# A change to a kernel

A Trainium2 kernel in raw Bass for eight cores. Each change is traced through the code before it is run; then its result is given, and at the end why.

## The inputs

From the reference program:

~~~python
kernel_name = 'mk_conv_preact_d2_conv_nchw256_b1e158'
_drawn_inputs = setup_inputs
def setup_inputs(seed: int = 0):
    np.random.seed(seed)
    _w = jnp.asarray
    def _rec_inputs():
        import jax
        import jax.numpy as jnp
        _gk = jax.random.key(seed)
        x = -0.000125 + 0.9999 * jax.random.normal(jax.random.fold_in(_gk, 1), (8, 256, 128, 128), jnp.float32)
        return x
    x = _rec_inputs()
    def _L0_conv_setup():
        import jax, jax.numpy as jnp
        import numpy as np
        HEADS = 4
        DIM_HEAD = 32
        EPS = 1e-05
        key = jax.random.key(seed)
        ks = jax.random.split(key, 4)
        B, dim, H, W = (8, 256, 128, 128)
        hidden = HEADS * DIM_HEAD
        x = jax.random.normal(ks[0], (B, dim, H, W), dtype=jnp.float32)
        qkv_w = jax.random.normal(ks[1], (3 * hidden, dim), dtype=jnp.float32) * (1.0 / np.sqrt(dim))
        conv_w = jax.random.normal(ks[2], (dim, hidden), dtype=jnp.float32) * (1.0 / np.sqrt(hidden))
        conv_b = jax.random.normal(ks[3], (dim,), dtype=jnp.float32) * 0.01
        gamma = jnp.ones((dim,), dtype=jnp.float32)
        beta = jnp.zeros((dim,), dtype=jnp.float32)
        return {'x': x, 'qkv_w': qkv_w, 'conv_w': conv_w, 'conv_b': conv_b, 'gamma': gamma, 'beta': beta}
    _L0_conv_all = _L0_conv_setup()
    _L0_conv_in = {k: v for k, v in _L0_conv_all.items() if k in ('qkv_w', 'conv_w', 'conv_b', 'gamma', 'beta', )}
    del _L0_conv_all
    def _L1_conv_setup():
        import jax, jax.numpy as jnp
        import numpy as np
        key = jax.random.key(seed)
        k1, k2, k3, k4 = jax.random.split(key, 4)
        B, C, O, H, W = (32, 256, 256, 56, 56)
        HID = max(C // 16, 8)
        x = jax.random.normal(k1, (B, C, H, W), dtype=jnp.float32)
        w_conv = jax.random.normal(k2, (O, C, 1, 1), dtype=jnp.float32) / np.sqrt(C)
        w_se1 = jax.random.normal(k3, (HID, C), dtype=jnp.float32) / np.sqrt(C)
        w_se_out = jax.random.normal(k4, (O * C, HID), dtype=jnp.float32) / np.sqrt(HID)
        return {'x': x, 'w_conv': w_conv, 'w_se1': w_se1, 'w_se_out': w_se_out}
    _L1_conv_all = _L1_conv_setup()
    _L1_conv_in = {k: v for k, v in _L1_conv_all.items() if k in ('w_conv', 'w_se1', 'w_se_out', )}
    del _L1_conv_all
    return {
        "x": x,
        "L0_conv_qkv_w": _L0_conv_in["qkv_w"],
        "L0_conv_conv_w": _L0_conv_in["conv_w"],
        "L0_conv_conv_b": _L0_conv_in["conv_b"],
        "L0_conv_gamma": _L0_conv_in["gamma"],
        "L0_conv_beta": _L0_conv_in["beta"],
        "L1_conv_w_conv": _L1_conv_in["w_conv"],
        "L1_conv_w_se1": _L1_conv_in["w_se1"],
        "L1_conv_w_se_out": _L1_conv_in["w_se_out"],
    }
def setup_inputs(seed=0):
    import zlib
    import numpy as np
    out = dict(_drawn_inputs(seed))
    spreads = {'L0_conv_gamma': (1.0, 0.6), 'L0_conv_beta': (0.0, 0.1)}
    factors = {'L0_conv_qkv_w': 8.0, 'L0_conv_conv_w': 8.0, 'L0_conv_conv_b': 8.0}
    for name, (base, spread) in spreads.items():
        noise = np.random.default_rng([zlib.crc32(name.encode()), seed]).standard_normal(out[name].shape)
        drawn = base * np.exp(spread * noise) if base else spread * noise
        out[name] = jnp.asarray(drawn.astype(out[name].dtype))
    for name, factor in factors.items():
        out[name] = (out[name] * factor).astype(out[name].dtype)
    return out
~~~

## The kernel

This version passes the check below. Parts that the changes do not touch are left out, as marked.

~~~python
import concourse.bass as bass
from concourse import mybir
from contextlib import ExitStack
F32 = mybir.dt.float32
F32R = mybir.dt.float32r
BF16 = mybir.dt.bfloat16
ALU = mybir.AluOpType
ACT = mybir.ActivationFunctionType
AXX = mybir.AxisListType.X
P = 128
HEADS, DH = 4, 32
HID = HEADS * DH
GC = 8
# ... lines 14 to 19 stand in the diff
    NCH = x.shape[0]
    NH = x.shape[2]
    N = NCH * T
    C = NH * P
    J = se1_t.shape[2]
    S1C = C + 2
    JS = P // J
# ... lines 27 to 31 left out
    with ctx:
        def sb(name, shape, dtype=F32):
            return ctx.enter_context(nc.sbuf_tensor(name, shape, dtype))
        def sem(name):
            return ctx.enter_context(nc.semaphore(name))
        x_sb = sb("x_sb", [P, NCH, NH, T])
        ident = sb("ident", [P, P])
        ones = sb("ones", [P, 2 * NT])
        spots = sb("spots", [P, P])
        group = sb("group", [P, P])
        headmask = sb("headmask", [P, P])
        wide = sb("wide", [P, NH * 3 * HID + NH * P])
        wT = wide[:, 0:NH * 3 * HID].rearrange("p (h o) -> p h o", h=NH)
        sT = wide[:, NH * 3 * HID:].rearrange("p (h c) -> p h c", h=NH)
        WB = wT[:, :, 0:C]
        wqk = sb("wqk", [P, 2, NH, 2 * HID], F32R)
        MThl = wqk[:, :, :, :].rearrange("p s h o -> p (s h o)")[:, 0:2 * C].rearrange("p (s c) -> p s c", s=2)
        convT = sb("convT", [P, C])
        w1T = sb("w1T", [P, NH, C])
        se1T = sb("se1T", [P, NH, J])
        vecs = sb("vecs", [P, 3, NH])
# ... lines 53 to 58 stand in the diff
        qc = work[:, 6 * T:8 * T].rearrange("p (u n) -> p u n", u=2)
        e_hl = sb("e_hl", [P, NT, 2, P], F32R)
        WS = e_hl[:, :, :, :].rearrange("p t s c -> p (t s c)").rearrange("p (s h o) -> p s h o", s=2, h=NH)
        xhl = sb("xhl", [P, 2, 2, NH, T], F32R)
        qhl = sb("qhl", [P, 2, 2 * T], F32R)
        qhl_tok = qhl[:, :, :].rearrange("p u (t s c) -> p u t s c", t=NT, s=2)
# ... lines 65 to 74 stand in the diff
        alpha = sb("alpha", [P, 2])
        acc = sb("acc", [P, S1C])
        k_sum = sb("k_sum", [P, 1])
# ... lines 78 to 84 stand in the diff
        gram_q = sb("gram_q", [P, HID])
        mu = sb("mu", [P, 2])
        bn = sb("bn", [P, NH, NCH, 6])
        mv = sb("mv", [P, 2, NH, 2])
        meanx = sb("meanx", [P, NH])
        MOST = NCH - 10
        SIDE = [MOST + 2 * n for n in range(3)]
        side_mean, side_sq, side_dev, side_dd, side_d = (ctxm[:, n * len(SIDE):(n + 1) * len(SIDE)] for n in range(5))
        side_shift = ctxm[:, 32:34]
        MORE = MOST / (NCH - MOST)
        sm = sb("sm", [P, 22, NH])
        (DEV, SVAR, RR, NB, DELTA, D2, VB, RS, A, TT, CC, SQS, AD, MEAN1, VAR1, DEV1, S1, R1,
         VEC, DD, NM, MR) = (sm[:, n, :] for n in range(22))
# ... lines 98 to 103 stand in the diff
        DV, NADSQ, ADSQ, DEVSQ, MEANX = NM, SVAR, D2, DEV, VAR1
        hid = convT[:, 0:4]
        sq_all = convT[:, 4:4 + NH * PAIRS].rearrange("p (n h) -> p h n", h=NH)
        sq_cols = [convT[:, 4 + NH * n:4 + NH * (n + 1)] for n in range(PAIRS)]
        sq_half = convT[:, 4 + NH * PAIRS:5 + NH * PAIRS]
# ... lines 109 to 115 stand in the diff
        raw_slots = [work[:, 2 * w * T:2 * (w + 1) * T].rearrange("p (c n) -> p c n", c=2) for w in (3, 0, 1)]
        raw_slots = [xt[:, 0, :].rearrange("p (c n) -> p c n", c=2), raw_slots[0],
                     xt[:, 1, :].rearrange("p (c n) -> p c n", c=2)] + raw_slots[1:]
        raw_slot = [n % 5 for n in range(PAIRS)]
        raw_use = [raw_slot[:n + 1].count(raw_slot[n]) for n in range(PAIRS)]
# ... lines 121 to 127 stand in the diff
        x1_first = xt_flat[:, 0:4 * T].rearrange("p (s h n) -> p s h n", s=2, h=NH)
        PS = ctx.enter_context(nc.psum_tensor("PS", [P, 8, T], F32))
        ps_k = [PS[:, 0, :], PS[:, 7, :]]
        ps_qc, ps_qt, ps_eT, ps_qT = PS[:, 1, :], PS[:, 2, :], PS[:, 3, :], PS[:, 4, :]
# ... lines 132 to 138 stand in the diff
        ps_gvar1 = PS[:, 1, 0:NH]
        def final(n, o, cols):
# ... lines 141 to 148 stand in the diff
        se_bounced, se_in = sem("se_bounced"), [sem(f"se_in{h}") for h in range(NH)]
        pool_step, consts = sem("pool_step"), sem("consts")
# ... lines 151 to 158 stand in the diff
        k_ps, negmax_ready, ek_ready, alpha_ready = (sem(n) for n in ("k_ps", "negmax_ready", "ek_ready", "alpha_ready"))
        eT_ps, eh_ready, el_ready, S_ps, acc_done = (sem(n) for n in ("eT_ps", "eh_ready", "el_ready", "S_ps", "acc_done"))
        xth_ready, xtl_ready = sem("xth_ready"), sem("xtl_ready")
        qc_ps, qc_sb, qt_ps, q_shift = (sem(n) for n in ("qc_ps", "qc_sb", "qt_ps", "q_shift"))
        q_exp, q_inv, qn_ready, qh_ready, ql_ready = (sem(n) for n in ("q_exp", "q_inv", "qn_ready", "qh_ready", "ql_ready"))
        qT_ps, qT_sb, gram_ps = sem("qT_ps"), sem("qT_sb"), sem("gram_ps")
        q_st = [sem(f"q_st{u}") for u in range(2)]
        sT_ps, sT_act, sT_dve, ctx_ps, ctxm_ready, mt_ps = (
            sem(n) for n in ("sT_ps", "sT_act", "sT_dve", "ctx_ps", "ctxm_ready", "mt_ps"))
        mth_ready, mtl_ready, mt_ready = (sem(n) for n in ("mth_ready", "mtl_ready", "mt_ready"))
        gram_ready, mu_ready, gm_ps, ymean_ps, pz_ready, yvar_ps, yvar_ready, a_ready = (
# ... lines 170 to 175 left out
        se1r_ready, hidden_ps, hidden_exp, weights_ready = (sem(n) for n in ("se1r_ready", "hidden_ps", "hidden_exp", "weights_ready"))
        wb_ps, wb_ready, wsh_ready, ws_ready, const_ps = (
            sem(n) for n in ("wb_ps", "wb_ready", "wsh_ready", "ws_ready", "const_ps"))
        x1f_ready, x1h_ready, x1l_pool, x1l_dve, x1_used = (sem(n) for n in ("x1f_ready", "x1h_ready", "x1l_pool", "x1l_dve", "x1_used"))
        stored = sem("stored")
# ... lines 181 to 183 left out
        LAST = ((0, slice(0, T)), (1, slice(0, T // 2)), (1, slice(T // 2, T)))
        block = ctx.enter_context(nc.Block())
        def mix_high_ready(engine, n):
            engine.wait_ge(q_in[raw_slot[n]], 16 * raw_use[n])
# ... lines 188 to 198 stand in the diff
                sp.dma_start(x_sb[:, c:c + size, :, :].rearrange("p c h n -> p c (h n)"),
                             x[c:c + size].rearrange("c p h n -> p c (h n)")).then_inc(x_in[n], 16)
                if n == 1:
                    sp.dma_start(wT[:, :, :], qkv_t).then_inc(wqk_in, 16)
            for h in range(NH):
                sp.dma_start(x_sb[:, NCH - 1, h, :], x[NCH - 1, :, h, :]).then_inc(x_last[h], 16)
# ... lines 205 to 212 left out
            def load_queries(n):
                if n >= 5:
                    sp.wait_ge(mixl_ready, n - 4)
                sp.dma_start(q_raw[n], q_dram[2 * n:2 * n + 2].rearrange("c p n -> p c n"))\
                  .then_inc(q_in[raw_slot[n]], 16)
            def load_se(h, k):
                js = slice(k * (J // SE_PIECES), (k + 1) * (J // SE_PIECES))
                dst = se_0 if h == 0 else xt[:, :, :].rearrange("p u c -> p (u c)").rearrange("p (j o) -> p j o", j=J // 2)
# ... lines 221 to 230 left out
            sp.dma_start(se_dram, se_w[1][:, 0:J // 2, :]).then_inc(se_bounced, 16)
# ... lines 232 to 236 left out
            for u in range(2):
                sp.wait_ge(q_st[u], 16 * (NCH // 2 - 2))
            sp.wait_ge(xtl_ready, NCH - 1)
# ... lines 240 to 251 stand in the diff
            for u in range(2):
                sp.wait_ge(q_st[u], 16 * (NCH // 2))
            sp.wait_ge(se_bounced, 16)
            sp.wait_ge(qc_ps, NCH)
            for n in range(5, PAIRS):
                load_queries(n)
                if n == 8:
                    sp.dma_start(se_1[0], se_dram).then_inc(se_in[1], 16)
# ... lines 260 to 272 left out
        def _(pool):
# ... lines 274 to 302 left out
            step(gp.tensor_tensor(side_dev, side_mean, bn[:, 1, 0, 1:2].to_broadcast([P, len(SIDE)]), ALU.subtract))
            step(gp.tensor_tensor(side_dd, side_dev, side_dev, ALU.mult))
            step(gp.tensor_scalar(side_d, side_dd, T / 2.0, None, ALU.mult))
            step(gp.tensor_tensor(halves[:, :, :, 2], side_sq[:, :, None].to_broadcast([P, len(SIDE), 4]),
                                  side_d[:, :, None].to_broadcast([P, len(SIDE), 4]), ALU.subtract))
            step(gp.tensor_copy(halves[:, :, :, 1], side_mean[:, :, None].to_broadcast([P, len(SIDE), 4])))
# ... lines 309 to 319 stand in the diff
                q4 = q_sb[:, u, :, :].rearrange("p (t e) d -> p t e d", e=HEADS)
                gp.tensor_tensor(q4, q4, qinv[:, u, :].rearrange("p (t e) -> p t e", e=HEADS)[:, :, :, None]
                                 .to_broadcast([P, NT, HEADS, DH]), ALU.mult).then_inc(qn_ready, 1)
            def low_q(g):
                pool.wait_ge(qh_ready, g + 1)
                gp.tensor_tensor(qhl_tok[:, g % 2, :, 1, :], q_tok[:, g % 2, :, :], qhl_tok[:, g % 2, :, 0, :].bitcast(F32),
                                 ALU.subtract).then_inc(ql_ready, 1)
            low_tokens(0)
            for g in range(NCH - 2):
# ... lines 329 to 339 stand in the diff
            def mix_low(n):
                if n < 3:
                    pool.wait_ge(mixh_act, n + 1)
                elif n % 2 == 0:
# ... lines 344 to 346 left out
                gp.tensor_tensor(q_pairs[n][:, :, 1, :], q_raw[n],
                                 q_pairs[n][:, :, 0, :].bitcast(F32), ALU.subtract).then_inc(mixl_ready, 1)
# ... lines 349 to 362 left out
            step(gp.tensor_tensor(CC, TT, A, ALU.mult))
            step(gp.tensor_tensor(CC, CC, vecs[:, 2, :], ALU.add))
            gp.tensor_tensor(MEAN1, CC, MEANX, ALU.add).then_inc(mean1_ready, 1)
            pool.wait_ge(se1_in, 16)
            gp.tensor_copy(se1R[:, :, :].rearrange("p h (j i) -> p (h j) i", i=JS),
                           se1T[:, :, :].rearrange("p h j -> p (h j)")[:, :, None].to_broadcast([P, NH * J, JS])).then_inc(se1r_ready, 1)
            pool.wait_ge(ring_full, NH * (PAIRS - 2))
# ... lines 370 to 379 stand in the diff
                low(1, h)
            for n in range(2, NCH):
                low(n, 0)
        @block.scalar
        def _(act):
# ... lines 385 to 391 stand in the diff
                    act.wait_ge(qc_ps, g - 1)
                sc.activation(xhl[:, g % 2, 0, :, :], x_sb[:, g, :, :], ACT.Copy).then_inc(xh_ready, 1)
            act.wait_ge(x_in[0], 16)
            for g in range(2):
                high(g)
            act.wait_ge(shift_ready, 1)
            for n, c in enumerate(SIDE):
# ... lines 399 to 405 left out
                sc.activation(side_out[:, 2 * n + 1, :, :], x_sb[:, c:c + 2, 1, :], ACT.Square, scale=-0.5,
                              bias=side_shift[:, 0:1], accum_out=side_sq[:, n:n + 1]).then_inc(side_sums, 1)
# ... lines 408 to 412 left out
            for w in (1, 0):
                cols = slice(w * HID, (w + 1) * HID)
                for h in range(NH):
                    sc.activation(wqk[:, 0, h, cols], wT[:, h, cols], ACT.Copy, scale=RR[:, h:h + 1]).then_inc(wh_ready, 1)
            def exp_k(g):
                u = g % 2
                act.wait_ge(negmax_ready, g + 1)
                if g >= 2:
                    act.wait_ge(eT_ps, g - 1)
                sc.activation(e_k[:, u, :], ps_k[u], ACT.Exp, bias=shifts[:, (g + 1) % 3, 0:1],
                              accum_out=k_sum[:, :] if g == NCH - 1 else None).then_inc(ek_ready, 1)
            def rescale(g):
                u = g % 2
                if g >= 2:
                    act.wait_ge(acc_done, g - 1)
                sc.activation(alpha[:, u:u + 1], shifts[:, g % 3, 0:1], ACT.Exp, scale=-1.0,
# ... lines 429 to 446 stand in the diff
                    act.wait_ge(qt_ps, g - 1)
                sc.activation(qc[:, g % 2, :], ps_qc, ACT.Identity, bias=qbias[:, 0:1]).then_inc(qc_sb, 1)
            def exp_q(g):
                act.wait_ge(q_shift, g + 1)
                sc.activation(q_sb[:, g % 2, :, :], q_sb[:, g % 2, :, :], ACT.Exp).then_inc(q_exp, 1)
            def high_q(g):
                act.wait_ge(qn_ready, g + 1)
                if g >= 2:
                    act.wait_ge(gram_ps, g - 1)
                sc.activation(qhl_tok[:, g % 2, :, 0, :], q_tok[:, g % 2, :, :], ACT.Copy).then_inc(qh_ready, 1)
            def copy_qT(g):
                act.wait_ge(qT_ps, g + 1)
                if g >= 2:
                    act.wait_ge(q_st[g % 2], 16 * (g // 2))
                sc.activation(qT[:, g % 2, :], ps_qT, ACT.Copy, accum_out=qs[:, g:g + 1]).then_inc(qT_sb, 1)
# ... lines 462 to 464 left out
            for g in range(NCH - 1):
                if g >= 1:
                    copy_eT(g - 1)
                if g >= 2:
                    high_q(g - 2)
                    exp_q(g - 1)
                    copy_qT(g - 2)
                exp_k(g)
                if g == 0:
# ... lines 474 to 507 stand in the diff
            sc.activation(RS, VB, ACT.Ln).then_inc(ylog_ready, 1)
            act.wait_ge(ylog_ready, 1)
            sc.activation(RS, RS, ACT.Exp, scale=-0.5).then_inc(ypow_ready, 1)
            def squares(n, h):
# ... lines 512 to 514 left out
                sc.activation(scratch[h], x_sb[:, 2 * n:2 * n + 2, h, :], ACT.Square,
                              scale=float(N) ** -0.5, bias=NB[:, h:h + 1], accum_out=sq_cols[n][:, h:h + 1]).then_inc(sq_done, 1)
# ... lines 517 to 524 left out
            for c, col in enumerate((sq_cols[PAIRS - 1][:, 1:2], sq_half)):
                act.wait_ge(ring_used, NH * PAIRS + c)
                sc.activation(scratch[1][:, c, :], x_sb[:, NCH - 2 + c, 1, :], ACT.Square,
                              scale=float(N) ** -0.5, bias=NB[:, 1:2], accum_out=col).then_inc(sq_done, 1)
# ... lines 529 to 531 left out
            sc.activation(R1, S1, ACT.Exp, scale=-0.5).then_inc(r1_ready, 1)
            act.wait_ge(r1_ready, 1)
            def high_mixed(n):
                for h in range(NH):
                    if n == 1:
                        act.wait_ge(ring_full, MIXED)
                    elif n == 2:
                        act.wait_ge(wb_ps, NH)
                    elif h == 0:
# ... lines 541 to 550 stand in the diff
            for n in range(2, NCH):
                high_mixed(n)
        @block.tensor
        def _(pe):
            mm = nc.tensor.matmul
            transpose = nc.tensor.transpose
            pe.wait_ge(consts, 1)
            def warm(n, dst=ps_k[0]):
                for _ in range(n):
                    mm(dst[:, 0:P], ident[:, :], ident[:, :], start=True, stop=True)
# ... lines 561 to 594 left out
            def tokens_of(dst, src):
                for t in range(NT):
                    last = transpose(dst[:, t * P:(t + 1) * P], src[:, t * P:(t + 1) * P], ident[:, :])
                return last
            def transpose_k(g):
                pe.wait_ge(ek_ready, g + 1)
                if g >= 1:
                    pe.wait_ge(el_ready, g)
                tokens_of(ps_eT, e_k[:, g % 2, :]).then_inc(eT_ps, 1)
# ... lines 604 to 608 left out
            def transpose_back(g):
                pe.wait_ge(qn_ready, g + 1)
                if g >= 1:
                    pe.wait_ge(qT_sb, g)
                for t in range(NT):
                    last = transpose(ps_qT[:, t * P:(t + 1) * P], q_tok[:, g % 2, t, :], ident[:, :])
                last.then_inc(qT_ps, 1)
            def product_S(g):
                pe.wait_ge(el_ready, g + 1)
# ... lines 618 to 641 stand in the diff
                if g >= 2:
                    transpose_k(g - 1)
                product_k(g)
                if g == 0:
                    pe.wait_ge(mr_ready, 1)
                    for h in range(NH):
                        ins = mm(ps_qbias, wT[:, h, 0:HID], MR[:, h:h + 1], start=(h == 0), stop=(h == NH - 1))
                    ins.then_inc(qbias_ps, 1)
                if g >= 2:
                    transpose_back(g - 2)
                if g == 1:
# ... lines 653 to 695 stand in the diff
                    if n >= 2:
                        pe.wait_ge(ring_used, NH * (n - 2) + h + 1)
                    for c in range(2):
                        for m, (a, b) in enumerate(PARTS):
                            last = mm(mix_ring[n % 2 * NH + h][:, c, :], MThl[:, a, h * P:(h + 1) * P],
                                      q_pairs[n][:, c, b, :], start=(m == 0), stop=(m == len(PARTS) - 1))
                        if c == 1 or (n, h) == (PAIRS - 1, NH - 1):
# ... lines 703 to 720 stand in the diff
                if n == 1:
                    pe.wait_ge(yvar_ready, 1)
# ... lines 723 to 725 left out
            mm(ps_gmean1, group[:, :], MEAN1, start=True, stop=True).then_inc(gmean1_ps, 1)
# ... lines 727 to 740 left out
            mm(ps_gvar1[:, 1:2], group[:, :], sq_half, start=False, stop=True).then_inc(gvar1_ps, 1)
            warm(3, ring[3])
            pe.wait_ge(se1r_ready, 1)
            pe.wait_ge(dev1_ready, 1)
            for h in range(NH):
# ... lines 746 to 762 stand in the diff
                if n == NCH - 1:
                    order = [(h, o, cols) for o, cols in LAST for h in range(NH)]
                for h, o, cols in order:
# ... lines 766 to 772 left out
                    for m, (a, b) in enumerate(PARTS):
                        last = mm(final(n, o, cols), WS[:, a, h, o * P:(o + 1) * P], parts[:, b, h, cols],
# ... lines 775 to 787 left out
        def _(dve):
# ... lines 789 to 871 left out
            def sums_q(g):
# ... lines 873 to 875 left out
                dve.drain()
                if g >= 2:
                    dve.wait_ge(qn_ready, g - 1)
                v_.reciprocal(qinv[:, u, :], qsum[:, :]).then_inc(q_inv, 1)
            def accumulate(g):
                u = g % 2
                dve.wait_ge(S_ps, g + 1)
                dve.wait_ge(alpha_ready, g + 1)
                v_.scalar_tensor_tensor(acc[:, :], acc[:, :], alpha[:, u:u + 1], ps_S, ALU.mult, ALU.add)\
# ... lines 885 to 892 stand in the diff
                maximum_k(g)
                if g == 1:
# ... lines 895 to 906 left out
            low_e(NCH - 2)
            sums_q(NCH - 2)
            dve.wait_ge(qt_ps, NCH)
# ... lines 910 to 916 stand in the diff
            v_.tensor_tensor(q_sb[:, (NCH - 1) % 2, :, :].rearrange("p (t e) d -> p t e d", e=HEADS), q4,
                             qm4[:, :, :, None].to_broadcast([P, NT, HEADS, DH]), ALU.subtract).then_inc(q_shift, 1)
            accumulate(NCH - 2)
            sums_q(NCH - 1)
            dve.wait_ge(S_ps, NCH)
# ... lines 922 to 955 stand in the diff
            v_.tensor_tensor(D2, ps_ymean, DELTA, ALU.mult)
            dve.drain()
            v_.tensor_scalar(VAR1, D2, EPS, None, ALU.subtract)
            dve.drain()
            dve.wait_ge(yvar_ps, 1)
            for h in range(NH):
                ins = v_.tensor_scalar(VB[:, h:h + 1], ps_yvar[:, h:h + 1], VAR1[:, h:h + 1], EPS, ALU.subtract, ALU.max)
            ins.then_inc(yvar_ready, 1)
# ... lines 964 to 984 left out
            v_.tensor_tensor(DEVSQ, ps_dev1, DEV1, ALU.mult).then_inc(vec1_ready, 1)
            dve.wait_ge(sq_done, NH * (PAIRS - 2))
            v_.tensor_reduce(SQS, sq_all[:, :, 0:PAIRS - 2], axis=AXX, op=ALU.add).then_inc(sqs_ready, 1)
            dve.wait_ge(r1_ready, 1)
            v_.tensor_tensor(DV, DEV1, R1, ALU.mult).then_inc(dev1_ready, 1)
            v_.tensor_tensor(VEC, VEC, R1, ALU.mult)
            dve.wait_ge(hidden_exp, 1)
            v_.tensor_scalar(hid[:, 1:2], hid[:, 0:1], 1.0, None, ALU.add)
            v_.tensor_copy(hid[:, 2:3], ps_hid)
# ... lines 994 to 1002 stand in the diff
                                        WS[:, 0, h, :].bitcast(F32), ALU.mult, ALU.subtract).then_inc(ws_ready, 1)
            for h in range(NH):
                v_.tensor_copy(WB[:, h, :], ps_wb[h]).then_inc(wb_ready, 1)
# ... lines 1006 to 1013 stand in the diff
                    dve.drain()
                for k, (o, cols) in enumerate(LAST if n == NCH - 1 else [(o, slice(0, T)) for o in range(NH)]):
                    dve.wait_ge(ring_full, MIXED + NH * n + k + 1)
                    v_.scalar_tensor_tensor(x_sb[:, n, o, cols], final(n, o, cols), DD[:, o:o + 1], x_sb[:, n, o, cols],
                                            ALU.add, ALU.add).then_inc(ring_used, 1)
def kernel(x, L0_conv_qkv_w, L0_conv_conv_w, L0_conv_conv_b, L0_conv_gamma, L0_conv_beta,
# ... lines 1020 to 1024 left out
    B, C, H, W = x.shape
    N, NH = H * W, C // P
    NCH = N // T
# ... lines 1028 to 1030 left out
    J = np.asarray(L1_conv_w_se1).shape[0]
    weights = {
# ... lines 1033 to 1047 left out
    ins = [nc.dram_tensor(name, a.shape, mybir.dt.from_np(a.dtype), kind="ExternalInput").ap()
           for name, a in maps[0].items()]
# ... lines 1050 to 1054 left out
~~~

## The check

Each version is built for the chip and then run in the instruction-level simulator with its race detector on. The run must end, and the outputs must be finite and agree with the reference within bounds. A version can fail by a data race, a semaphore race, a deadlock, NaN or inf, wrong values, a read of memory that it has not written, or a refusal by the build. The simulator fills memory that was never written with NaN and refuses most reads of bytes that still belong to an earlier tile.

## Change 1, to the kernel above

~~~diff
--- before.py
+++ after.py
@@ -14,6 +14,7 @@
 T = 512
 NT = T // P
 EPS = 1e-5
+LN_EXP_SET = 6
 BIG = 3.0e38
 PARTS = ((0, 0), (0, 1), (1, 0))
 def block_program(nc, x, x_tok, qkv_t, conv_t, vecs_in, w1_t, se1_t, se_w, out):
@@ -53,6 +54,7 @@
         work = sb("work", [P, 8 * T])
         side_out = work[:, :].bitcast(BF16).rearrange("p (s c n) -> p s c n", c=2, n=T)
         e_k = work[:, 0:2 * T].rearrange("p (u n) -> p u n", u=2)
+        e_tok = e_k[:, NCH % 2, :].rearrange("p (t c) -> p t c", t=NT)
         q_sb = work[:, 2 * T:4 * T].rearrange("p (u a d) -> p u a d", u=2, d=DH)
         q_tok = work[:, 2 * T:4 * T].rearrange("p (u t c) -> p u t c", u=2, t=NT)
         qT = work[:, 4 * T:6 * T].rearrange("p (u n) -> p u n", u=2)
@@ -65,10 +67,6 @@
         xt = sb("xt", [P, 2, NT * C])
         xt_v = xt[:, :, :].rearrange("p u (t c) -> p u t c", t=NT)
         xt_hl = sb("xt_hl", [P, NT, S1C + C], F32R)
-        x0_flat = xhl[:, 0, :, :, :].rearrange("p s h n -> p (s h n)")
-        xt_last = [x0_flat[:, s * NT * C:(s + 1) * NT * C].rearrange("p (t c) -> p t c", t=NT) for s in range(2)]
-        e_last = xhl[:, 1, :, :, :].rearrange("p s h n -> p (s h n)")[:, 0:NT * 2 * P].rearrange("p (t s c) -> p t s c", t=NT, s=2)
-        e_of = [e_hl] * (NCH - 1) + [e_last]
         qm = sb("qm", [P, NT * HEADS])
         qsum = sb("qsum", [P, NT * HEADS])
         shifts = sb("shifts", [P, 3, 2])
@@ -78,7 +76,7 @@
         sinv = sb("sinv", [P, 1])
         qbias = sb("qbias", [P, 1])
         eps = sb("eps", [P, 1])
-        vbm = sb("vbm", [P, P])
+        vbias = sb("vbias", [P, P])
         ctxm = sb("ctxm", [P, P])
         MT = sb("MT", [P, C])
         gram = sb("gram", [P, 2 * HID])
@@ -98,6 +96,7 @@
         DEVS, D2S, VS = (sm[:, n:n + 2, :] for n in (0, 4, 6))
         pz = bn[:, :, :, :].rearrange("p h c s -> p (h c s)")[:, 0:C]
         spread = pz[:, :].rearrange("p (h c) -> p h c", h=NH)
+        z_diag = gram[:, HID:2 * HID]
         bn_rest = bn[:, :, :, :].rearrange("p h c s -> p (h c s)")[:, C:]
         qs = bn_rest[:, 0:NCH]
         qinv = bn_rest[:, NCH:NCH + 2 * NT * HEADS].rearrange("p (u a) -> p u a", u=2)
@@ -109,7 +108,7 @@
         se1R = gram[:, :].rearrange("p (h m) -> p h m", h=NH)
         weights = sT[:, 1, :]
         xt_flat = xt_hl[:, :, :].rearrange("p t c -> p (t c)")
-        pair_slots = [xhl[:, 1, :, :, :],
+        pair_slots = [xhl[:, 0, :, :, :],
                       xt_flat[:, 0:4 * T].rearrange("p (c s n) -> p c s n", c=2, s=2),
                       qhl[:, :, :].rearrange("p c (s n) -> p c s n", s=2)]
         q_pairs = [pair_slots[n % 3] for n in range(PAIRS)]
@@ -121,7 +120,7 @@
         q_raw = [raw_slots[raw_slot[n]] for n in range(PAIRS)]
         scratch = [wide[:, h * T:(h + 1) * T].bitcast(BF16).rearrange("p (c n) -> p c n", c=2) for h in range(NH)]
         se_0 = work[:, :].rearrange("p (j o) -> p j o", j=J)
-        se_1 = [xhl[:, 0, :, :, :].rearrange("p s h n -> p (s h n)").bitcast(F32).rearrange("p (j o) -> p j o", j=J // 2),
+        se_1 = [xhl[:, 1, :, :, :].rearrange("p s h n -> p (s h n)").bitcast(F32).rearrange("p (j o) -> p j o", j=J // 2),
                 xt[:, :, :].rearrange("p u c -> p (u c)").rearrange("p (j o) -> p j o", j=J // 2)]
         def se_sb(h, j):
             return se_0[:, j, :] if h == 0 else se_1[j // (J // 2)][:, j % (J // 2), :]
@@ -132,7 +131,7 @@
         ps_S, ps_gram = PS[:, 5, 0:S1C], PS[:, 6, 0:2 * HID]
         mix_ring = [PS[:, 2 * n:2 * n + 2, :] for n in range(4)]
         ring = [PS[:, n, :] for n in (4, 5, 6, 7)]
-        ps_sT, ps_ctx = [PS[:, 3, 0:P], PS[:, 2, 0:P]], PS[:, 3, C:C + P]
+        ps_sT, ps_ctx = [PS[:, 3, 0:P], PS[:, 2, 0:P]], PS[:, 7, 0:P]
         ps_mt, ps_gm = PS[:, 5, 0:C], PS[:, 3, 0:C]
         ps_wb = [PS[:, 2, 0:C], PS[:, 3, 0:C]]
         ps_gmean1, ps_dev1, ps_hid, ps_const = PS[:, 0, 0:NH], PS[:, 0, 8:8 + NH], PS[:, 0, 16:17], PS[:, 0, 24:24 + NH]
@@ -141,8 +140,7 @@
             return (PS[:, 3, :] if cols.start else ring[n % 2 * NH + o])[:, cols]
         ps_gmean, ps_gvar = (PS[:, 4, n:n + NH] for n in (0, 8))
         ps_ymean, ps_yvar = PS[:, 4, 64:64 + NH], PS[:, 6, 2 * HID:2 * HID + NH]
-        ps_ctxm = PS[:, 7, 0:P]
-        ps_qbias, ps_vbias = PS[:, 4, 0:1], PS[:, 0, P:2 * P]
+        ps_qbias, ps_vbias = PS[:, 4, 0:1], PS[:, 5, 0:P]
         x_in = [sem(f"x_in{n}") for n in range(len(pieces))]
         x_last = [sem(f"x_last{h}") for h in range(NH)]
         wqk_in, wc_in, w1_in, se1_in, vec_in = (sem(n) for n in ("wqk_in", "wc_in", "w1_in", "se1_in", "vec_in"))
@@ -151,8 +149,9 @@
         shift_seen, shift_ready, side_sums, side_ready = (sem(n) for n in ("shift_seen", "shift_ready", "side_sums", "side_ready"))
         xmost_ready, xstat_ready, xmean_ps, xvar_ready, xgvar_ps = (sem(n) for n in ("xmost_ready", "xstat_ready", "xmean_ps", "xvar_ready", "xgvar_ps"))
         xdev_ready, wh_ready, wl_ready = (sem(n) for n in ("xdev_ready", "wh_ready", "wl_ready"))
-        mr_ready, spread_ready, qbias_ps, qbias_ready, vbias_ps, vbm_ready = (
-            sem(n) for n in ("mr_ready", "spread_ready", "qbias_ps", "qbias_ready", "vbias_ps", "vbm_ready"))
+        mr_ready, spread_ready, qbias_ps, qbias_ready, vbias_ps, vbias_ready = (
+            sem(n) for n in ("mr_ready", "spread_ready", "qbias_ps", "qbias_ready", "vbias_ps", "vbias_ready"))
+        etok_ready, ksum_ready, zdiag_ready = sem("etok_ready"), sem("ksum_ready"), sem("zdiag_ready")
         xlog_ready, ylog_ready, ypow_ready, log1_ready = (sem(n) for n in ("xlog_ready", "ylog_ready", "ypow_ready", "log1_ready"))
         xt_in = [sem(f"xt_in{u}") for u in range(2)]
         xh_ready, xl_ready = sem("xh_ready"), sem("xl_ready")
@@ -188,11 +187,11 @@
             if n >= 3:
                 engine.wait_ge(ring_full, NH * (n - 2))
             elif n == 0:
-                engine.wait_ge(S_ps, NCH)
+                engine.wait_ge(qc_ps, NCH - 1)
             elif n == 1:
                 engine.wait_ge(S_ps, NCH - 1)
             else:
-                engine.wait_ge(gram_ps, NCH)
+                engine.wait_ge(gram_ps, NCH - 1)
         @block.sync
         def _(sp):
             for n, (c, size) in enumerate(pieces):
@@ -240,12 +239,11 @@
             load_queries(0)
             sp.wait_ge(qt_ps, NCH)
             load_queries(1)
-            sp.wait_ge(xtl_ready, NCH)
+            sp.wait_ge(S_ps, NCH)
             load_queries(2)
+            load_queries(3)
             spill(NCH - 2)
-            sp.wait_ge(eT_ps, NCH)
-            load_queries(3)
-            sp.wait_ge(ql_ready, NCH)
+            sp.wait_ge(gram_ps, NCH)
             sp.wait_ge(qT_ps, NCH)
             load_queries(4)
             spill(NCH - 1)
@@ -309,11 +307,8 @@
             pool.sem_inc(side_ready, 1)
             def low_tokens(g):
                 pool.wait_ge(xth_ready, g + 1)
-                if g < NCH - 1:
-                    low, high = xt_hl[:, :, S1C:S1C + C], xt_hl[:, :, 0:C]
-                else:
-                    low, high = xt_last[1], xt_last[0]
-                gp.tensor_tensor(low, xt_v[:, g % 2, :, :], high.bitcast(F32), ALU.subtract).then_inc(xtl_ready, 1)
+                gp.tensor_tensor(xt_hl[:, :, S1C:S1C + C], xt_v[:, g % 2, :, :], xt_hl[:, :, 0:C].bitcast(F32),
+                                 ALU.subtract).then_inc(xtl_ready, 1)
             def scale_q(g):
                 u = g % 2
                 pool.wait_ge(q_inv, g + 1)
@@ -329,11 +324,9 @@
                 scale_q(g)
                 low_tokens(g + 1)
                 low_q(g)
-            low_tokens(NCH - 1)
             scale_q(NCH - 2)
             low_q(NCH - 2)
             scale_q(NCH - 1)
-            pool.wait_ge(ql_ready, NCH)
             def mix_high(n):
                 mix_high_ready(pool, n)
                 gp.tensor_copy(q_pairs[n][:, :, 0, :], q_raw[n]).then_inc(mixh_pool, 1)
@@ -370,10 +363,10 @@
             step(gp.tensor_copy(x1_first[:, 0, :, :], x_sb[:, 0, :, :]))
             gp.tensor_tensor(x1_first[:, 1, :, :], x_sb[:, 0, :, :], x1_first[:, 0, :, :].bitcast(F32),
                              ALU.subtract).then_inc(x1f_ready, 1)
-            pool.wait_ge(weights_ready, P // (4 * JS))
+            pool.wait_ge(weights_ready, 1)
             def low(n, h):
                 pool.wait_ge(x1h_ready, NH * (n - 1) + h + 1)
-                b = n % 2
+                b = (n + 1) % 2
                 gp.tensor_tensor(xhl[:, b, 1, h, :], x_sb[:, n, h, :], xhl[:, b, 0, h, :].bitcast(F32),
                                  ALU.subtract).then_inc(x1l_pool, 1)
             for h in range(NH):
@@ -385,7 +378,9 @@
             sc = nc.scalar
             act.wait_ge(wqk_in, 16)
             act.wait_ge(consts, 1)
-            sc.activation(sinv[:, :], ones[:, 0:1], ACT.Ln)
+            sc.add_instruction(mybir.InstLoadActFuncSet(name=nc.get_next_instruction_name(), act_func_set_id=LN_EXP_SET,
+                                                        ins=[], outs=[]))
+            sc.activation(sinv[:, :], ones[:, 0:1], ACT.Exp)
             sc.activation(xt_hl[:, :, C:S1C], ones[:, 0:NT * (S1C - C)].rearrange("p (t c) -> p t c", t=NT), ACT.Copy)
             def high(g):
                 if g >= 2:
@@ -429,18 +424,14 @@
                               bias=shifts[:, (g + 1) % 3, 0:1]).then_inc(alpha_ready, 1)
             def copy_eT(g):
                 act.wait_ge(eT_ps, g + 1)
-                if g == NCH - 1:
-                    act.wait_ge(qc_ps, NCH)
-                elif g >= 1:
+                if g >= 1:
                     act.wait_ge(S_ps, g)
-                sc.activation(e_of[g][:, :, 0, :], ps_eT.rearrange("p (t c) -> p t c", t=NT), ACT.Copy).then_inc(eh_ready, 1)
+                sc.activation(e_hl[:, :, 0, :], ps_eT.rearrange("p (t c) -> p t c", t=NT), ACT.Copy).then_inc(eh_ready, 1)
             def high_tokens(g):
                 act.wait_ge(xt_in[g % 2], 16 * (g // 2 + 1))
-                if g == NCH - 1:
-                    act.wait_ge(qc_ps, NCH - 1)
-                elif g >= 1:
+                if g >= 1:
                     act.wait_ge(S_ps, g)
-                sc.activation(xt_last[0] if g == NCH - 1 else xt_hl[:, :, 0:C], xt_v[:, g % 2, :, :], ACT.Copy).then_inc(xth_ready, 1)
+                sc.activation(xt_hl[:, :, 0:C], xt_v[:, g % 2, :, :], ACT.Copy).then_inc(xth_ready, 1)
             def copy_qc(g):
                 act.wait_ge(qc_ps, g + 1)
                 if g >= 2:
@@ -474,34 +465,42 @@
                     act.wait_ge(qbias_ready, 1)
                 copy_qc(g)
                 rescale(g)
+                if g == 0:
+                    act.wait_ge(vbias_ps, 1)
+                    sc.activation(vbias[:, :], ps_vbias, ACT.Copy).then_inc(vbias_ready, 1)
                 if g == 1:
                     exp_q(0)
                 if g >= 1:
                     high_tokens(g)
                 if g + 2 < NCH:
                     high(g + 2)
-            high_tokens(NCH - 1)
             copy_eT(NCH - 2)
+            high_q(NCH - 3)
             exp_q(NCH - 2)
             exp_k(NCH - 1)
             copy_qc(NCH - 1)
-            high_q(NCH - 3)
-            copy_eT(NCH - 1)
+            act.wait_ge(eT_ps, NCH)
+            sc.activation(e_tok, ps_eT.rearrange("p (t c) -> p t c", t=NT), ACT.Copy).then_inc(etok_ready, 1)
+            rescale(NCH - 1)
             copy_qT(NCH - 3)
-            rescale(NCH - 1)
             high_q(NCH - 2)
             exp_q(NCH - 1)
-            copy_qT(NCH - 2)
+            last_alpha = alpha[:, (NCH - 1) % 2:(NCH - 1) % 2 + 1]
+            act.wait_ge(acc_done, NCH - 1)
+            act.wait_ge(alpha_ready, NCH)
+            sc.activation(k_sum[:, :], acc[:, C:C + 1], ACT.Identity, scale=last_alpha, bias=k_sum[:, 0:1]).then_inc(ksum_ready, 1)
+            act.wait_ge(ksum_ready, 1)
+            sc.activation(z_diag, ident[:, :], ACT.Copy, scale=k_sum[:, 0:1]).then_inc(zdiag_ready, 1)
             def mix_high(n):
                 mix_high_ready(act, n)
                 sc.activation(q_pairs[n][:, :, 0, :], q_raw[n], ACT.Copy).then_inc(mixh_act, 1)
             mix_high(0)
             act.wait_ge(sT_ps, 1)
             sc.activation(sT[:, 0, :], ps_sT[0], ACT.Copy, scale=RR[:, 0:1]).then_inc(sT_act, 1)
-            high_q(NCH - 1)
-            copy_qT(NCH - 1)
+            copy_qT(NCH - 2)
             act.wait_ge(mt_ps, 1)
             sc.activation(MT[:, :], ps_mt, ACT.Copy).then_inc(mt_ready, 1)
+            copy_qT(NCH - 1)
             sc.activation(MThl[:, 0, :], ps_mt, ACT.Copy).then_inc(mth_ready, 1)
             mix_high(1)
             act.wait_ge(yvar_ready, 1)
@@ -541,10 +540,10 @@
                         act.wait_ge(x1_used, n - 2)
                     else:
                         act.wait_ge(ring_full, MIXED + NH * (n - 1))
-                    sc.activation(xhl[:, n % 2, 0, h, :], x_sb[:, n, h, :], ACT.Copy).then_inc(x1h_ready, 1)
-            high_mixed(1)
+                    sc.activation(xhl[:, (n + 1) % 2, 0, h, :], x_sb[:, n, h, :], ACT.Copy).then_inc(x1h_ready, 1)
             act.wait_ge(hidden_ps, 1)
             sc.activation(hid[:, 0:1], ps_hid, ACT.Exp, scale=-1.0).then_inc(hidden_exp, 1)
+            high_mixed(1)
             for h in range(NH):
                 act.wait_ge(wb_ps, h + 1)
                 sc.activation(WS[:, 0, h, :], ps_wb[h], ACT.Copy, scale=R1[:, h:h + 1]).then_inc(wsh_ready, 1)
@@ -618,24 +617,20 @@
                 pe.wait_ge(xtl_ready, g + 1)
                 if g >= 1:
                     pe.wait_ge(acc_done, g)
-                dst, e = ps_S, e_of[g]
-                if g == NCH - 1:
-                    dst = ps_S[:, 0:C]
+                if g == 0:
+                    pe.wait_ge(vbias_ready, 1)
                 for t in range(NT):
-                    if g == NCH - 1:
-                        high, low = xt_last[0][:, t, :], xt_last[1][:, t, :]
-                    else:
-                        high, low = xt_hl[:, t, 0:S1C], xt_hl[:, t, S1C:S1C + C]
-                    mm(dst, e[:, t, 0, :], high, start=(t == 0), stop=False)
-                    mm(ps_S[:, 0:C], e[:, t, 0, :], low, start=False, stop=False)
-                    last = mm(dst, e[:, t, 1, :], high, start=False, stop=(t == NT - 1))
+                    high, low = xt_hl[:, t, 0:S1C], xt_hl[:, t, S1C:S1C + C]
+                    mm(ps_S, e_hl[:, t, 0, :], high, start=(t == 0), stop=False)
+                    mm(ps_S[:, 0:C], e_hl[:, t, 0, :], low, start=False, stop=False)
+                    last = mm(ps_S, e_hl[:, t, 1, :], high, start=False, stop=(t == NT - 1))
                 last.then_inc(S_ps, 1)
             def gram_matrix(g):
                 pe.wait_ge(ql_ready, g + 1)
                 for t in range(NT):
                     last = mm(ps_gram, qhl_tok[:, g % 2, t, 0, :],
                               qhl_tok[:, g % 2, t, :, :].rearrange("p s c -> p (s c)"),
-                              start=(g == 0 and t == 0), stop=(g == NCH - 1 and t == NT - 1))
+                              start=(g == 0 and t == 0), stop=False)
                 last.then_inc(gram_ps, 1)
             warm(3)
             for g in range(NCH - 1):
@@ -653,43 +648,55 @@
                     transpose_k(0)
                     transpose_q(0)
                 product_q(g)
+                if g == 0:
+                    pe.wait_ge(spread_ready, 1)
+                    for h in range(NH):
+                        ins = mm(ps_vbias, spread[:, h, :], wT[:, h, 2 * HID:3 * HID], start=(h == 0), stop=(h == NH - 1))
+                    ins.then_inc(vbias_ps, 1)
                 if g >= 1:
                     product_S(g - 1)
                 if g >= 2:
                     gram_matrix(g - 2)
                 if g >= 1:
                     transpose_q(g)
+            transpose_k(NCH - 2)
             product_k(NCH - 1)
-            transpose_k(NCH - 2)
             product_q(NCH - 1)
             transpose_back(NCH - 3)
             transpose_k(NCH - 1)
+            gram_matrix(NCH - 3)
             transpose_q(NCH - 1)
             product_S(NCH - 2)
-            product_S(NCH - 1)
-            pe.wait_ge(spread_ready, 1)
-            for h in range(NH):
-                ins = mm(ps_vbias, spread[:, h, :], wT[:, h, 2 * HID:3 * HID], start=(h == 0), stop=(h == NH - 1))
-            ins.then_inc(vbias_ps, 1)
-            gram_matrix(NCH - 3)
+            pe.wait_ge(etok_ready, 1)
+            pe.wait_ge(xt_in[(NCH - 1) % 2], 16 * (NCH // 2))
+            pe.wait_ge(acc_done, NCH - 1)
+            for t in range(NT):
+                ins = mm(ps_S[:, 0:C], e_tok[:, t, :], xt_v[:, (NCH - 1) % 2, t, :], start=(t == 0), stop=(t == NT - 1))
+            ins.then_inc(S_ps, 1)
             transpose_back(NCH - 2)
+            pe.wait_ge(q_shift, NCH)
             pe.wait_ge(acc_done, NCH)
             for h in range(NH):
                 ins = transpose(ps_sT[h], acc[:, h * P:(h + 1) * P], ident[:, :])
             ins.then_inc(sT_ps, 1)
-            pe.wait_ge(wc_in, 16)
-            pe.wait_ge(vbm_ready, 1)
-            mm(ps_mt, vbm[:, :], convT[:, :], start=True, stop=False)
             gram_matrix(NCH - 2)
+            pe.wait_ge(vbias_ready, 1)
+            pe.wait_ge(zdiag_ready, 1)
+            mm(ps_ctx, z_diag, vbias[:, :], start=True, stop=False)
             pe.wait_ge(sT_act, 1)
             pe.wait_ge(sT_dve, 1)
             for h in range(NH):
-                ins = mm(ps_ctx, sT[:, h, :], wT[:, h, 2 * HID:3 * HID], start=(h == 0), stop=(h == NH - 1))
+                ins = mm(ps_ctx, sT[:, h, :], wT[:, h, 2 * HID:3 * HID], start=False, stop=(h == NH - 1))
             ins.then_inc(ctx_ps, 1)
+            pe.wait_ge(qn_ready, NCH)
+            for t in range(NT):
+                last_q = q_tok[:, (NCH - 1) % 2, t, :]
+                ins = mm(ps_gram[:, 0:HID], last_q, last_q, start=False, stop=(t == NT - 1))
+            ins.then_inc(gram_ps, 1)
+            pe.wait_ge(wc_in, 16)
+            pe.wait_ge(ctxm_ready, 1)
+            mm(ps_mt, ctxm[:, :], convT[:, :], start=True, stop=True).then_inc(mt_ps, 1)
             transpose_back(NCH - 1)
-            pe.wait_ge(ctxm_ready, 1)
-            mm(ps_mt, ctxm[:, :], convT[:, :], start=False, stop=True).then_inc(mt_ps, 1)
-            gram_matrix(NCH - 1)
             def mixed(n):
                 pe.wait_ge(mixl_ready, n + 1)
                 for h in range(NH):
@@ -703,18 +710,17 @@
                             last.then_inc(ring_full, 1)
             pe.wait_ge(qc_sb, NCH)
             pe.wait_ge(q_shift, NCH)
-            warm(2)
             pe.wait_ge(mt_ready, 1)
             pe.wait_ge(gram_ready, 1)
             mm(ps_gm, gram_q[:, :], MT[:, :], start=True, stop=True).then_inc(gm_ps, 1)
+            pe.wait_ge(pz_ready, 1)
+            for h in range(NH):
+                ins = mm(ps_yvar[:, h:h + 1], pz[:, h * P:(h + 1) * P], ones[:, 0:1], start=True, stop=True)
+            ins.then_inc(yvar_ps, 1)
             pe.wait_ge(mu_ready, 1)
             for h in range(NH):
                 ins = mm(ps_ymean[:, h:h + 1], MT[:, h * P:(h + 1) * P], mu[:, 1:2], start=True, stop=True)
             ins.then_inc(ymean_ps, 1)
-            pe.wait_ge(pz_ready, 1)
-            for h in range(NH):
-                ins = mm(ps_yvar[:, h:h + 1], pz[:, h * P:(h + 1) * P], ones[:, 0:1], start=True, stop=True)
-            ins.then_inc(yvar_ps, 1)
             for n in range(PAIRS):
                 if n == 0:
                     pe.wait_ge(mtl_ready, 1)
@@ -746,17 +752,16 @@
                 ins = mm(ps_hid, se1R[:, h, :], DV[:, h:h + 1], start=(h == 0), stop=(h == NH - 1))
             ins.then_inc(hidden_ps, 1)
             warm(4, ring[3])
+            pe.wait_ge(weights_ready, 1)
             for h in range(NH):
                 pe.wait_ge(se_in[h], SE_IN[h])
                 for v in range(P // (4 * JS)):
-                    if h == 0:
-                        pe.wait_ge(weights_ready, v + 1)
                     for q in range(4):
                         ins = mm(ps_wb[h][32 * q:32 * (q + 1), :], weights[:, 32 * v:32 * (v + 1)],
                                  se_sb(h, 4 * q + v), start=False, stop=(v == 3))
                 ins.then_inc(wb_ps, 1)
             for n in range(NCH):
-                parts = x1_first if n == 0 else xhl[:, n % 2, :, :, :]
+                parts = x1_first if n == 0 else xhl[:, (n + 1) % 2, :, :, :]
                 for o in range(NH):
                     pe.wait_ge(ring_used, MIXED + NH * (n - 2) + o + 1)
                 order = [(h, o, slice(0, T)) for h in range(NH) for o in range(NH)]
@@ -885,8 +890,8 @@
                   .then_inc(acc_done, 1)
             def low_e(g):
                 dve.wait_ge(eh_ready, g + 1)
-                v_.tensor_tensor(e_of[g][:, :, 1, :], ps_eT.rearrange("p (t c) -> p t c", t=NT),
-                                 e_of[g][:, :, 0, :].bitcast(F32), ALU.subtract).then_inc(el_ready, 1)
+                v_.tensor_tensor(e_hl[:, :, 1, :], ps_eT.rearrange("p (t c) -> p t c", t=NT),
+                                 e_hl[:, :, 0, :].bitcast(F32), ALU.subtract).then_inc(el_ready, 1)
             for g in range(NCH - 1):
                 if g >= 1:
                     low_e(g - 1)
@@ -910,7 +915,6 @@
             q4 = ps_qt.rearrange("p (t e d) -> p t e d", t=NT, d=DH)
             qm4 = qm[:, :].rearrange("p (t e) -> p t e", e=HEADS)
             v_.tensor_reduce(qm4, q4, axis=AXX, op=ALU.max)
-            low_e(NCH - 1)
             dve.drain()
             dve.wait_ge(qT_ps, NCH - 2)
             dve.wait_ge(ql_ready, NCH - 2)
@@ -922,34 +926,27 @@
             dve.wait_ge(alpha_ready, NCH)
             last_alpha = alpha[:, (NCH - 1) % 2:(NCH - 1) % 2 + 1]
             v_.scalar_tensor_tensor(acc[:, 0:C], acc[:, 0:C], last_alpha, ps_S[:, 0:C], ALU.mult, ALU.add).then_inc(acc_done, 1)
-            v_.scalar_tensor_tensor(k_sum[:, :], acc[:, C:C + 1], last_alpha, k_sum[:, :], ALU.mult, ALU.add)
-            dve.wait_ge(vbias_ps, 1)
-            v_.tensor_tensor(vbm[:, :], ps_vbias, headmask[:, :], ALU.mult).then_inc(vbm_ready, 1)
-            dve.drain()
+            dve.wait_ge(ksum_ready, 1)
             v_.reciprocal(sinv[:, :], k_sum[:, :])
             dve.wait_ge(sT_ps, 1)
             v_.tensor_scalar(sT[:, 1, :], ps_sT[1], RR[:, 1:2], None, ALU.mult).then_inc(sT_dve, 1)
             dve.drain()
             dve.wait_ge(ctx_ps, 1)
             v_.scalar_tensor_tensor(ctxm[:, :], ps_ctx, sinv[:, 0:1], headmask[:, :], ALU.mult, ALU.mult).then_inc(ctxm_ready, 1)
-            u = (NCH - 1) % 2
-            dve.wait_ge(qh_ready, NCH)
-            v_.tensor_tensor(qhl_tok[:, u, :, 1, :], q_tok[:, u, :, :], qhl_tok[:, u, :, 0, :].bitcast(F32),
-                             ALU.subtract).then_inc(ql_ready, 1)
             dve.wait_ge(gram_ps, NCH)
             v_.tensor_copy(gram[:, 0:HID], ps_gram[:, 0:HID])
             dve.drain()
             v_.scalar_tensor_tensor(gram_q[:, :], ps_gram[:, HID:2 * HID], 2.0, gram[:, 0:HID], ALU.mult, ALU.add)\
               .then_inc(gram_ready, 1)
+            dve.wait_ge(vec_in, 16)
+            dve.wait_ge(gm_ps, 1)
+            v_.scalar_tensor_tensor(pz[:, :], ps_gm, 1.0 / N, MT[:, :], ALU.mult, ALU.mult).then_inc(pz_ready, 1)
             dve.wait_ge(qT_sb, NCH)
             v_.tensor_reduce(mu[:, 0:1], qs[:, :], axis=AXX, op=ALU.add)
             dve.drain()
             v_.tensor_scalar(mu[:, 1:2], mu[:, 0:1], 1.0 / N, None, ALU.mult).then_inc(mu_ready, 1)
             dve.wait_ge(mth_ready, 1)
             v_.tensor_tensor(MThl[:, 1, :], ps_mt, MThl[:, 0, :].bitcast(F32), ALU.subtract).then_inc(mtl_ready, 1)
-            dve.wait_ge(vec_in, 16)
-            dve.wait_ge(gm_ps, 1)
-            v_.scalar_tensor_tensor(pz[:, :], ps_gm, 1.0 / N, MT[:, :], ALU.mult, ALU.mult).then_inc(pz_ready, 1)
             dve.wait_ge(ymean_ps, 1)
             v_.tensor_copy(DELTA, ps_ymean)
             dve.drain()
@@ -994,9 +991,7 @@
             dve.drain()
             v_.reciprocal(hid[:, 3:4], hid[:, 1:2])
             dve.drain()
-            for v in range(P // (4 * JS)):
-                cols = slice(32 * v, 32 * (v + 1))
-                v_.tensor_scalar(weights[:, cols], spots[:, cols], hid[:, 2:3], hid[:, 3:4], ALU.mult, ALU.mult).then_inc(weights_ready, 1)
+            v_.tensor_scalar(weights, spots[:, :], hid[:, 2:3], hid[:, 3:4], ALU.mult, ALU.mult).then_inc(weights_ready, 1)
             for h in range(NH):
                 dve.wait_ge(wsh_ready, h + 1)
                 v_.scalar_tensor_tensor(WS[:, 1, h, :], ps_wb[h], R1[:, h:h + 1],
@@ -1006,8 +1001,8 @@
             for n in range(NCH):
                 if 2 <= n + 1 < NCH:
                     dve.wait_ge(x1h_ready, NH * (n + 1))
-                    v_.tensor_tensor(xhl[:, (n + 1) % 2, 1, 1, :], x_sb[:, n + 1, 1, :],
-                                     xhl[:, (n + 1) % 2, 0, 1, :].bitcast(F32), ALU.subtract).then_inc(x1l_dve, 1)
+                    v_.tensor_tensor(xhl[:, n % 2, 1, 1, :], x_sb[:, n + 1, 1, :],
+                                     xhl[:, n % 2, 0, 1, :].bitcast(F32), ALU.subtract).then_inc(x1l_dve, 1)
                 if n == 0:
                     dve.wait_ge(const_ps, 1)
                     v_.tensor_tensor(DD, CC, ps_const, ALU.add)
~~~

### Trace

1. The diff, in order.
- `LN_EXP_SET = 6`; `e_tok`, a view of `work` half `NCH % 2`; `xt_last`, `e_last`, `e_of` go; `vbm` becomes `vbias`; `z_diag = gram[:, HID:2*HID]`.
- `pair_slots[0]` moves to xhl half 0, `se_1[0]` to xhl half 1. `ps_ctx` moves to bank 7, `ps_vbias` to bank 5; `ps_ctxm` goes.
- Semaphores `vbias_ready`, `etok_ready`, `ksum_ready`, `zdiag_ready`.
- `mix_high_ready` and SP load waits change.
- Pool: `low_tokens` and `low_q` for the last chunk go; `weights_ready` becomes one increment; the final xhl parity flips.
- Scalar: explicit table load, vbias copy, `e_tok` copy, `k_sum`, `z_diag`, copy order.
- PE: last S product in F32 from `e_tok` and `xt_v`; last Gram from `q_tok`; ctx opened by `z_diag`; yvar before ymean.
- Vector: `low_e(NCH-1)`, `vbm` and last `low_q` go; pz moves up.

2. Sizes: x is 256 by 128x128 per core, T=512, so NCH=32, NH=2, C=256, J=16, JS=8, PAIRS=16. S1C=258. `e_k` has halves u=0 and 1. Is `e_tok` on the half of chunk 31? 31%2=1, while NCH%2=0, so `e_tok` takes half 0, last used by chunk 30. `transpose_k(30)` reads half 0; the scalar waits `eT_ps >= 32` before the copy, and transposes complete in order. `exp_k(31)` writes half 1. Closed.

3. `ps_vbias` in bank 5 shares with `ps_S` and is written at g=0 after `spread_ready`. The first `ps_S` write is `product_S(0)` at g=1, guarded by `vbias_ready`, which the scalar copy increments on completion. The scalar waits `vbias_ps` after `rescale(0)`. Does PE reach that matmul without needing later scalar work? At g=0 it runs product_k(0), qbias, product_q(0), then vbias; scalar supplies the qbias-dependent copy. `spread_ready` comes from an earlier statistics step whose lines are left out; `spread` is a view of `pz`, in `bn`. Formerly the wait stood at the end, so its producer must not wait for later main-loop work. The producer is not printed; `mr_ready` is its sibling. `wT` V columns come from `wqk_in`, and are not scaled: `act` scales wqk, not wT. `MR` uses the same form. The V bias is thus the same quantity as before.

4. vbias algebra. Before, `vbm` (masked vbias) was multiplied by convT and added to ctxm's product. Now ctx = z·vbias + S·V, times sinv, masked. z_diag = diag(k_sum), so sinv·k_sum·vbias = vbias. Rows of ps_ctx are key channels; `mm(ps_ctx, z_diag, vbias)` gives z[p]·vbias[p,c], with vbias equal on every row since spread is broadcast. Equal in value.

5. k_sum: `exp_k(31)` sets `accum_out=k_sum`; the scalar then adds acc[:, C]·last_alpha. Chunks 0..30 accumulate column C from the ones columns of `xt_hl`; the last product writes only `ps_S[:, 0:C]`, and vector updates only acc[:, 0:C]. So acc[:, C] stays at chunk 30's value. `acc_done >= 31` follows accumulate(30). Is `alpha_ready >= 32` already incremented? `rescale(31)` precedes and supplies it on the same queue. It reads k_sum written by its own earlier `exp_k(31)`; is that ordered? `etok_ready`'s wait `eT_ps >= 32` requires transpose_k(31), which waits `ek_ready >= 32`. Ordered. Vector `reciprocal(sinv)` waits ksum_ready, and the drain before ctxm covers sinv.

6. z_diag lies in `gram[:, 128:256]`. Does the vector touch it? It copies only `gram[:, 0:HID]`; `se1R` overwrites the whole of gram on Pool after mean1, far later, after gram_ps and mt. PE's z_diag read precedes ctx_ps. Closed by that chain.

7. `ps_ctx` in bank 7 is `ps_k[1]`. Chunk 31 used `ps_k[1]`; exp_k(31) read it, and maximum_k on vector. PE's z_diag matmul waits zdiag_ready, after exp_k(31) on the scalar; negmax_ready 32 preceded it. Mixed products into mix_ring[3] (banks 6,7) occur after mtl_ready, after ctxm. Closed.

8. Last S: `e_tok` F32 and `xt_v` F32 operands, 256 columns in bank 5, all legal. `xt_v` half 1 waits `xt_in[1] >= 16*16`: chunks 1,3..31 give 16 loads. Does SP's load of chunk 31 into xt half 1 wait for chunk 29? `xtl_ready >= 31` line precedes; sufficient for 29 as loads go by parity. Who overwrites xt half 1? raw slot 2, `load_queries(2)`, now after `S_ps >= 32`. raw slot 0 is xt half 0, `load_queries(0)`; chunk 30's tokens are read by low_tokens(30), xtl_ready 31. Closed. `load_queries(3)` fills work 0:2T, both e_k halves, after S_ps 32: e_tok read by then, and e_k half 1 via eT_ps 32. `load_queries(1)`: slot is w=3, qc; after qt_ps 32. `load_queries(4)` is work 2T:4T = q_sb, after gram_ps 32 and qT_ps 32: transpose_back(31) and the last Gram read done. High_q and low_q for 30 done.

9. Deadlock check at the tail. low_tokens on Pool: loop g<30 runs low_tokens(g+1) up to 30. xth_ready: `high_tokens` runs g=1..30 in the loop, chunk 0 in the loop's printed g==0 hidden part. `scale_q(31)` gives qn_ready 32. PE: transpose_k(30), product_k(31), whose ps_k[1] needs chunk 29's exp. transpose_k(30) waits ek 31 and el_ready 30, which is low_e(29), run in vector loop g=30. transpose_k(31) waits el_ready 31: low_e(30) after copy_eT(30), which waits S_ps 30: product_S(29) ran at g=30. product_q(31) runs after qc copies. transpose_back(29) needs qn 30 and qT_sb 29, from copy_qT(28) in loop g=30. gram_matrix(29) waits ql_ready 30, needing qh_ready 30 = high_q(29), placed before exp_q(30). Pool low_q(29) is in its loop. exp_q(30) needs q_shift 31, vector in loop g=30. copy_qc(31) waits qt_ps 30. Then scalar waits eT_ps 32: PE reaches it before anything from later scalar steps. gram_matrix(29) is after it. rescale(31) waits acc_done 30, from loop. copy_qT(29), high_q(30) waits gram_ps 29. exp_q(31) waits q_shift 32: vector requires qT_ps 30 and ql_ready 30, met. Then acc_done 31 = accumulate(30), after S_ps 31, product_S(30), which follows transpose_q(31), needing qc_sb 32. Closed.

10. After that: PE last S, transpose_back(30) waits qT_sb 30 = copy_qT(29): done. `ps_sT[1]` overwrites bank 2 (ps_qt): q_shift 32 guards. `ps_sT[0]` overwrites bank 3 ps_eT: etok copied, and low_e(30) done. gram_matrix(30) needs ql 31: Pool. Scalar mix_high(0) waits q_in slot 0 and `qc_ps >= 31`: xhl half 0 holds chunk 30, read by product_k and product_q(30); qc_ps 31 covers it and load 0 is on SP before later waits. sT_act, copy_qT(30), mt_ps. PE ctx needs z_diag, met. Last Gram needs qn 32, then mt, then transpose_back(31) needs qT_sb 31: copy_qT(30) precedes mt_ps wait. copy_qT(31) after MT. No cycle.

11. Gram: the last product writes only `ps_gram[:, 0:HID]`, in F32 the full q·q; earlier chunks form hh + 2hl by gram_q. Flags continue accumulation. Does any bank 6 `start=True` intervene? ps_yvar in bank 6 now precedes ymean, after gram_ready: vector's Gram reads are done. Do yvar's reads still precede mixed's bank 6 (n=1, `yvar_ready`)? Yes.

12. Moved pz: `pz` overlaps bn[0:C] and `spread`; spread's read is now early. qs and qinv lie past C. mth copy of `ps_mt` on the scalar and vector's mtl: bank 5 read ACT then DVE, ordered by mth_ready; MT copy earlier. VB waits yvar_ps and uses VAR1. The yvar writes bank 6 while nothing reads it; vector's ymean read is bank 4. Bank 4 ymean against copy_qT(31): mu_ready follows qT_sb 32. And does `ps_gm` in bank 3 collide? ps_sT[0] was read before.

13. `mix_high` n=2 uses qhl, with wait `gram_ps >= 31`: chunk 31 no longer uses qhl. n=1 uses xt_hl with S_ps 31: product_S(30) is its last reader. Both fit. SE piece: `se_1[0]` in xhl half 1, chunk 31's input, loaded after `qc_ps >= 32`. Pair slot 0 uses xhl half 0 until pair 15. High_mixed(1) now writes half (1+1)%2=0 after `ring_full >= MIXED`, all mixing done; high_mixed(2) writes half 1 after `wb_ps >= 2`, SE pieces read. n=3: x1_used 1, half 0 last used by n=1. Parts and Pool use the same parity; vector's n+1 uses n%2 = (n+2)%2. Consistent.

14. Hidden order: high_mixed(1) after hidden_exp removes nothing needed earlier. weights_ready is incremented once, waits are 1; the whole 128-column tile is written. The table load: set 6 is meant to hold both Exp and Ln, which saves table switches. The Trainium skill names `natural_log_exp_and_others` but gives no number. The scale pointer for Copy on z_diag and `Identity` with pointer bias are forms used elsewhere. z_diag reads k_sum after ksum_ready: ordered.

15. F32 z_diag and vbias matmuls, and F32 writes into `e_tok`, keep plain F32 consumers. `pair_slots[0]` shape equals before. Apart from SP's load of `se_1[0]` into `xhl`, F32R tiles are written by activation or subtract, unchanged.

16. No fault stands after the waits are counted. The riskiest new access is the early vbias in bank 5, closed by `pe.wait_ge(vbias_ready, 1)` before product_S(0); its unprinted producer and set number 6 leave residual doubt. The forecast is a pass.

Verdict before the run: it passes the check (chance of passing: 77 in 100).

### Result

The version passed the check. It also gave the right result on a Trainium2 chip.

## Why change 1 passed

A near version failed with a data race:

~~~text
PsumBankConflict: PSUM bank conflict (core 0): Activation READ(PS) and the earlier PE WRITE(PS) both use PSUM bank 3, partitions 0-31, and nothing orders them: the earlier instruction is PE instruction #1294 and engine Activation is only synchronized with PE instructions through #1289.
Prior Instruction I-3477 :  PE Matmult wait:S[zdiag_ready]>=1 out=[dt.float32@PS_set+1792:[[4096, 128], [1, 128]]] in=[dt.float32@vbias_set:[[128, 128], [1, 128]], dt.float32@gram_set+128:[[256, 128], [1, 128]]] start_tensor_calc=True stop_tensor_calc=False tile_size=(128, 128) tile_position=(0, 0) 
[cut]
~~~

From that version to this one:

~~~diff
--- before.py
+++ after.py
@@ -132,5 +132,5 @@
         mix_ring = [PS[:, 2 * n:2 * n + 2, :] for n in range(4)]
         ring = [PS[:, n, :] for n in (4, 5, 6, 7)]
-        ps_sT, ps_ctx = [PS[:, 3, 0:P], PS[:, 2, 0:P]], PS[:, 3, C:C + P]
+        ps_sT, ps_ctx = [PS[:, 3, 0:P], PS[:, 2, 0:P]], PS[:, 7, 0:P]
         ps_mt, ps_gm = PS[:, 5, 0:C], PS[:, 3, 0:C]
         ps_wb = [PS[:, 2, 0:C], PS[:, 3, 0:C]]
~~~

The place that could most easily break is `mm(ps_ctx, z_diag, vbias[:, :], start=True, stop=False)`. It follows the transposes into `ps_sT`, and its waits are `vbias_ready` and `zdiag_ready`; the waits on `sT_act` and `sT_dve` come only after it. So it may run while Activation still executes `sc.activation(sT[:, 0, :], ps_sT[0], ...)`, which reads bank 3.

The line that keeps it right is the one that sets `ps_ctx` to `PS[:, 7, 0:P]`. Bank 7 is also `ps_k[1]`, last read for chunk 31 by `exp_k(31)` and, through `negmax_ready`, by the vector maximum. `zdiag_ready` comes later than `exp_k(31)` on the scalar queue, so both reads are finished.

The near version put `ps_ctx` at `PS[:, 3, C:C + P]`. Its message names the PE Matmult waiting on `zdiag_ready` with output at PS+1792, which is 3·512+256: bank 3, column 256. The Activation instruction is cut from the message; on the printed scalar queue after `z_diag`, only the `ps_sT[0]` copy reads bank 3 without waiting for PE work later than that matmul. The columns are disjoint, yet the bank is shared. The deciding rule, that two engines may not touch one bank and quadrant unordered, stands in the Trainium skill's PSUM page; the message reports the same conflict. The old kernel was protected because its first `ps_ctx` write stood after the wait on `sT_act`.

The trace in hindsight. The forecast was right. Step 7 decided it by checking bank 7's earlier users, though it did not note that the `z_diag` matmul precedes the `sT_act` wait, which makes bank 3 unusable.

Step 8 is false: it has the "`xtl_ready >= 31` line" precede the load of chunk 31. `load_queries(0)` directly follows that wait, and only query loads, spills and the load of `se_1[0]` are printed after it. The wait covers `low_tokens(30)` on xt half 0; the token load of chunk 31 and its own guard are left out.

Step 9 misplaces chunk 0's tokens: the scalar loop's `if g == 0:` branches are printed and hold only the `qbias_ready` wait, the `vbias_ps` wait and the vbias copy, so that call must stand in lines left out. Step 1 is wrong that Pool loses a last `low_q`: Pool only drops the wait `pool.wait_ge(ql_ready, NCH)`, and the last subtraction goes from the vector engine. Step 15 overlooks that Pool's `gp.tensor_copy` also writes F32R tiles, in `mix_high` and `x1_first`.

Step 3's producer of `spread_ready`, step 9's chunk 0 tokens and q_shift count, and step 14's set number rested on lines left out or a guess. The passing chip run settles that `spread_ready` arrives and that set 6 gave right results there.

To carry over. When a matmul is moved ahead of the waits that used to precede it, check every unordered reader of its output bank, by bank and not by columns. Then check that its remaining waits cover the last readers of the bank it moves to.
